# A change to a kernel

A Trainium2 kernel in raw Bass. Each change is traced through the code before it is run; then its result is given, and at the end why.

## The inputs

The reference program's inputs, by name, type and shape:

~~~text
L0_attn_x: float32 [8, 512, 128]
L0_attn_Wq: float32 [128, 128]
L0_attn_bq: float32 [128]
L0_attn_Wdown: float32 [128, 32]
L0_attn_bdown: float32 [32]
L0_attn_Wup: float32 [32, 256]
L0_attn_bup: float32 [256]
L0_attn_Wout: float32 [128, 128]
L0_attn_bout: float32 [128]
L0_ffn_w_gate: int32 [384, 128]
L0_ffn_w_up: int32 [384, 128]
L0_ffn_w_down: int32 [128, 384]
L1_attn_hormone_vectors: float32 [2, 64]
L1_attn_norm_w: float32 [128]
L1_attn_in_proj_w: float32 [128, 512]
L1_attn_conv_w: float32 [256, 4]
L1_attn_conv_b: float32 [256]
L1_attn_x_proj_w: float32 [256, 96]
L1_attn_dt_proj_w: float32 [64, 256]
L1_attn_dt_proj_b: float32 [256]
L1_attn_A_log: float32 [256, 16]
L1_attn_D: float32 [256]
L1_attn_out_proj_w: float32 [256, 128]
L1_ffn_Wg: float32 [128, 8]
L1_ffn_Ws1: float32 [128, 256]
L1_ffn_Ws3: float32 [128, 256]
L1_ffn_Ws2: float32 [256, 128]
L1_ffn_We1: float32 [8, 128, 256]
L1_ffn_We3: float32 [8, 128, 256]
L1_ffn_We2: float32 [8, 256, 128]
~~~

## The kernel

This version passes the check below. Parts that the changes do not touch are left out, as marked.

~~~python
from contextlib import ExitStack
import numpy as np
import concourse.bass as bass
from concourse import mybir
F32 = mybir.dt.float32
BF16 = mybir.dt.bfloat16
I32 = mybir.dt.int32
U32 = mybir.dt.uint32
ALU = mybir.AluOpType
ACT = mybir.ActivationFunctionType
AX = mybir.AxisListType
B, T, D = 8, 512, 128
# ... lines 13 to 162 left out
def layer0(nc, outer, left, right, io, moe, ident, norm_w, w_loaded, layer1_loads, hold, first, w, banks, begin):
# ... lines 164 to 505 left out
    def scalar(act):
# ... lines 507 to 552 left out
        def main(layer1):
# ... lines 554 to 560 left out
            for b in range(1, B + 2):
                new, old, pre, last, after = b <= B, 1 < b, b > 2, b == B, b == B + 1
# ... lines 563 to 596 left out
                if old:
# ... lines 598 to 604 left out
                if old:
# ... lines 606 to 608 left out
                if old:
# ... lines 610 to 629 left out
    def vector(dve):
# ... lines 631 to 823 left out
        def main(layer1):
# ... lines 825 to 837 left out
            for b in range(1, B + 2):
                new, old, pre, after = b <= B, 1 < b, b > 2, b == B + 1
# ... lines 840 to 864 left out
                if old:
# ... lines 866 to 875 left out
                if old:
# ... lines 877 to 889 left out
                if old:
# ... lines 891 to 906 left out
    def tensor(pe):
# ... lines 908 to 1036 left out
        def main(layer1):
# ... lines 1038 to 1046 left out
            for b in range(1, B + 2):
                new, old, pre, last, after = b <= B, 1 < b, b > 2, b == B, b == B + 1
# ... lines 1049 to 1054 left out
                if old:
# ... lines 1056 to 1079 left out
                if old:
# ... lines 1081 to 1088 left out
                    turn_scores(b, 1)
                if old:
                    spread_exp(b - 1, 4)
                    spread_exp(b - 1, 5)
                    sum_values(b - 1, 0)
                if new:
                    shift(b, 0)
                if old:
                    spread_exp(b - 1, 6)
                    spread_exp(b - 1, 7)
                if new:
                    shift(b, 1)
                if last:
                    layer1["x_proj"](1, 0)
                if after:
                    layer1["project_u"](2, 1, (2, 3))
                if old:
                    ffn_gate(b - 1, 0)
                    ffn_up(b - 1, 0)
                    spread_exp(b - 1, 8)
                    spread_exp(b - 1, 9)
                    sum_values(b - 1, 1)
                    ffn_gate(b - 1, 1)
                    spread_exp(b - 1, 10)
                    ffn_up(b - 1, 1)
                    if last:
                        layer1["dt_proj"](1, 0)
                    if after:
                        layer1["project_z"](2, 0)
                    spread_exp(b - 1, 11)
                    spread_exp(b - 1, 12)
                    ffn_gate(b - 1, 2)
                    spread_exp(b - 1, 13)
                    sum_values(b - 1, 2)
                    ffn_up(b - 1, 2)
                    if last:
                        layer1["dt_proj"](1, 1)
                    if after:
                        layer1["project_z"](2, 1)
                    spread_exp(b - 1, 14)
                    spread_exp(b - 1, 15)
                if new:
                    sum_exp(b)
                if old:
                    sum_values(b - 1, 3)
                    project_out(b - 1)
                if b + 2 <= B:
                    turn_x(b + 2)
                    latent(b + 2)
                if b == B - 1:
                    pe.wait_ge(w_loaded, 16 * (len(layer1_loads) + 1))
                    pe.wait_ge(begin["tapped"], 1)
                    pe.wait_ge(exp_done.sem, exp_done.at(b))
                    layer1["project_u"](1, 0, range(CONV))
                    layer1["project_u"](1, 1, range(CONV))
        def tail(k):
            if k == 3:
                pre_turn(B, 0)
            if k == 4:
                pre_turn(B, 1)
            if k == 5:
                gate_logits(B)
            if k == 9:
                ranks(1)
        return main, tail
    done = dict(x1=x1_done, scored=scored, route=route, sent=sent, xr_out=xr_out, xt2_out=xt2_out, ht2_out=ht2_out)
    return dict(sync=sync, gpsimd=gpsimd, scalar=scalar, vector=vector, tensor=tensor, done=done)
def layer1(nc, outer, left, right, io, moe, out, ident, w_loaded, n_loads, hold, first, w, banks, begin, before):
    def sb(name, shape, dt=F32):
        return left.enter_context(nc.sbuf_tensor(name, shape, dt))
    def early(name, shape, dt=F32):
        return right.enter_context(nc.sbuf_tensor(name, shape, dt, side="right"))
    def count(name, per, by=1):
        return Count(outer.enter_context(nc.semaphore(name)), per, by)
    NA = 12
    NR = 5
    NX = 6
    NO = 4
    NB = 3
    Q4 = 6
# ... lines 1169 to 1175 stand in the diff
    xt = early("y_xt", [128, 2, T])
    zr = early("zr", [128, ST, T])
    conv = early("conv", [128, 2, ST, T])
    xd = early("xd", [RDT + 2 * N, T])
    dtu = early("dtu", [128, 2, ST, T])
    ez, rz = dtu[:, 0], dtu[:, 1]
    az, wz = conv[:, 0], conv[:, 1]
    rest = wz
    part = early("y_part", [128, ST, 3, T], BF16)
    block_in = early("block_in", [96, NB, 4, T], BF16)
    by_row = slots[:].rearrange("p r c -> p (r c)")
    decays = [early("decays0", [128, 4 * T])[:], early("decays1", [128, 4 * T])[:], by_row[:, 0:4 * T], None, by_row[:, 4 * T:8 * T]]
    def quad(n):
        return n % 3 if n < Q4 else (n - Q4 + 3) % 4
    def home(n):
        return decays[4 if quad(n) == 3 and n >= QS else quad(n)]
    def use(n):
        return sum(quad(m) == quad(n) for m in range(n + 1))
    spread, a_neg, ht, wtap, ur = (first[n] for n in ("spread", "a_neg", "ht", "wtap", "ur"))
    sz, b_rep, c_rep = ([early(f"{n}0", [128, *shape]), None] for n, shape in (("sz", [ST, T]), ("b_rep", [T]), ("c_rep", [T])))
    xr = sb("y_xr", [128, B, TT, D])
    decays[3] = xr[:, B // 2:].rearrange("p b t d -> p (b t d)")
    yt = sb("yt", [128, ST, T])
    wm = sb("wm", [128, NR, 3 * FF1])
    xg = sb("xg", [128, NX, 2, D + 1])
    xgt = sb("xgt", [128, 2, 256])
    hs = sb("hs", [128, NA, T])
    y1 = sb("y1", [128, T])
    sg = sb("sg", [128, 2, T])
    g_in = sb("g_in", [128, 2, T])
    hid = sb("y_hid", [128, 2, T])
    os = sb("os", [128, NO, 2, D])
    u = [first["u0"], sb("u1", [128, ST, T])]
    sz[1], b_rep[1], c_rep[1] = sb("sz1", [128, ST, T]), sb("b_rep1", [128, T]), sb("c_rep1", [128, T])
    p_du, p_misc, p_o, p_g, p_u = (banks[n] for n in ("p_s_du", "p_k_misc", "p_acc_o", "p_a0_g", "p_a1_u"))
    p_y, p_acc = banks["p_eb_y_acc"][:, 0], banks["p_eb_y_acc"][:, 1]
    xr_in = [outer.enter_context(nc.semaphore(f"xr_in{i}")) for i in range(2)]
    xt_in = [count(f"xt_in{i}", 1, 16) for i in range(2)]
    ht_in = [count(f"ht_in{i}", 1, 16) for i in range(2)]
    bc_out = count("bc_out", 1, 16)
    bc_in = count("bc_in", 2, 16)
    (U0, U1, Z0, Z1, XD, DT0, DT1) = range(1, 8)
    prep_full = count("y_prep_full", DT1)
    prep_free = count("y_prep_free", DT1)
    begin["u_taken"] = prep_free
    z_done = count("z_done", 1)
    u_done = count("u_done", 2)
    sp_exp = count("sp_exp", 1)
    sp_one = count("sp_one", 1)
    sp_ln = count("sp_ln", 1)
    sp_step = count("sp_step", 2)
    dt_step = count("dt_step", 4)
    part1 = count("y_part1", 2)
    rest1 = count("y_rest1", 2)
    part2 = count("y_part2", 2)
    part3 = count("y_part3", 2)
    stacked = [count(f"y_stacked{i}", 3 * 4, 16) for i in range(ST)]
    dt_out = [count(f"dt_out{i}", 1, 16) for i in range(ST)]
    decays_in = [count(f"decays_in{i}", 1, 16) for i in range(4)]
    du_full = count("du_full", GROUPS)
    da_done = count("da_done", GROUPS)
    dbu_done = count("dbu_done", GROUPS)
    scanned = count("scanned", GROUPS)
    hc_done = count("hc_done", GROUPS // 2)
    hc_too = count("hc_too", len(BY_VECTOR))
    gathered = count("gathered", GROUPS // 4)
    y1_done = count("y1_done", ST)
    y_done = count("y_done", ST)
    acc_full = count("acc_full", ST)
    res_done = count("res_done", 1)
    g_full = count("g_full", 1)
    g_copied = count("g_copied", 1)
    hid_done = count("y_hid_done", 1)
    u_full = count("u_full", 1)
    half_done = count("half_done", 1)
    down_done = count("down_done", 1)
    wm_in = [count(f"wm_in{i}", 1, 16) for i in range(NR)]
    xg_in = [count(f"xg_in{i}", 1, 16) for i in range(NX)]
    xg_turned = count("xg_turned", 1)
    xg_copied = count("xg_copied", 1)
# ... lines 1256 to 1296 left out
    def sync(sp):
# ... lines 1298 to 1408 left out
        def batch(b, p, old, new, nxt, tail):
# ... lines 1410 to 1443 left out
                    if k in (20, 22, 23):
                        stack(b + 1, 0, (20, 22, 23).index(k))
                    if k in (25, 26, 27):
                        stack(b + 1, 1, k - 25)
                if b == 7 and k in (1, 2, 3, 4):
                    store(k)
                if b == B + 1 and k in (1, 2, 3, 9):
                    store(min(k, 4) + 4)
        def main(tail):
            sp.wait_ge(before["x1"].sem, before["x1"].at(B))
            hold(sp)
            load_decays(1, 2)
            schedule(batch, tail)
            sp.wait_ge(stored, 16 * B)
            for i in range(NO):
                sp.wait_ge(os_out[i].sem, os_out[i].at(2 * NTILE // NO))
        return dict(load_ht=load_ht, load_xt=load_xt, store_bc=store_bc, repeat_bc=repeat_bc, store_dt=store_dt, load_decays=load_decays,
                    stack=stack), main
    def gpsimd(pool):
        start(pool, [dt_step, hc_done, y_done, hid_done])
        def steps(b, p, s):
            if s == 0:
                pool.wait_ge(sp_step.sem, sp_step.at(b))
            pool.wait_ge(dt_out[s].sem, dt_out[s].at(b - 1))
            nc.gpsimd.tensor_tensor(dtu[:, 0, s], ez[:, s], rz[:, s], ALU.add).then_inc(dt_step.sem, 1)
            pool.wait_ge(dt_step.sem, dt_step.at(b, 2 * s + 1))
            if s == 0:
                pool.wait_ge(u_done.sem, u_done.at(b))
            nc.gpsimd.tensor_tensor(dtu[:, 1, s], dtu[:, 0, s], u[p][:, s], ALU.mult).then_inc(dt_step.sem, 1)
        def times_c(b, p, i):
            pool.wait_ge(scanned.sem, scanned.at(b, 2 * i + 2))
            if i == 0:
                pool.wait_ge(bc_in.sem, bc_in.at(b))
            n = (GROUPS * (b - 1) + 2 * i) % NA
            nc.gpsimd.tensor_tensor(hs[:, n:n + 2], hs[:, n:n + 2], c_rep[p][:].unsqueeze(1).to_broadcast([128, 2, T]), ALU.mult)\
                .then_inc(hc_done.sem, 1)
        def hidden(v):
            pool.wait_ge(half_done.sem, half_done.at(v))
            nc.gpsimd.tensor_tensor(hid[:, v % 2], hid[:, v % 2], g_in[:, v % 2], ALU.mult).then_inc(hid_done.sem, 1)
        def gate_y(b, p, s):
            pool.wait_ge(y1_done.sem, y1_done.at(b, s + 1))
            if s == 0:
                pool.wait_ge(acc_full.sem, acc_full.at(b - 1))
                pool.wait_ge(z_done.sem, z_done.at(b))
            nc.gpsimd.tensor_tensor(yt[:, s], y1[:], sz[p][:, s], ALU.mult).then_inc(y_done.sem, 1)
        def send(kk, t):
            if kk == 0 and t == 0:
                pool.wait_ge(before["route"].sem, before["route"].at(2))
                hold(pool)
            if kk == 1 and t == 0:
                pool.wait_ge(sent[0], 16 * GT)
                nc.gpsimd.tensor_copy(slots[:, GT:2 * GT, D], second[:, 1]).then_inc(second_set, 1)
                pool.wait_ge(second_set, 1)
                hold(pool)
            nc.gpsimd.indirect_dma_start(moe["rows"][1], bass.IndirectOffsetOnAxis(ap=position[:, 1, kk, t:t + 1], axis=0),
                                         slots[:, GT + t], None).then_inc(sent[kk], 16)
        def fetch(b, kk, t):
            grp, i = divmod(b - 1, 4)
            if t == 0:
                if kk:
                    pool.wait_ge(brought[b - 1][0], 16 * TT)
                else:
                    pool.wait_ge(xr_in[grp], 16)
                    for n in range(NO):
                        pool.wait_ge(os_out[n].sem, os_out[n].at((grp + 1) * NTILE // NO))
                    if b < B:
                        pool.wait_ge(res_done.sem, res_done.at(b))
                hold(pool)
            nc.gpsimd.indirect_dma_start(xr[:, b - 1, t], None, moe["sums"][grp],
                                         bass.IndirectOffsetOnAxis(ap=position[:, grp, kk, TT * i + t:TT * i + t + 1], axis=0),
                                         compute_op=ALU.add).then_inc(brought[b - 1][kk], 16)
        def batch(b, p, old, new, nxt, tail):
            q = 1 - p
            for k in range(GROUPS):
                if tail:
                    tail(k)
                turn = GROUPS * (b - 1) + k - 14
                if 0 <= turn < 4 * GT and turn % 2 == 0:
                    send(*divmod(turn // 2, GT))
                if nxt and k in (16, 18):
                    steps(b + 1, q, (k - 16) // 2)
                for _, _, j, v in due(b, k, "hidden"):
                    hidden(v)
                if old and k == 0:
                    times_c(b - 1, q, GROUPS // 2 - 1)
                if new and k and k % 2 == 0 and not (b == B and k // 2 - 1 in BY_VECTOR):
                    times_c(b, p, k // 2 - 1)
                if old and k == 5:
                    gate_y(b - 1, q, 1)
                if new and k == 21:
                    gate_y(b, p, 0)
                if (b, k) in bring:
                    fetch(*bring[b, k])
        def main(tail):
            schedule(batch, tail)
            for kk in range(2):
                pool.wait_ge(before["sent"][kk], 16 * GT)
                pool.wait_ge(sent[kk], 16 * GT)
        return dict(steps=steps), main
    def scalar(act):
        start(act, [prep_free, z_done, u_done, sp_exp, sp_one, sp_ln, part1, part2, da_done, g_copied, xg_copied, os_done])
        def copy_out(b, n, to, rows=slice(0, 128), func=ACT.Copy, **how):
            act.wait_ge(prep_full.sem, prep_full.at(b, n))
            nc.scalar.activation(to, bank(b, n)[rows, :], func, **how).then_inc(prep_free.sem, 1)
        def convolved(b, s):
            act.wait_ge(u_done.sem, u_done.at(b - 1, s + 1))
            copy_out(b, U0 + s, ur[:, s], func=ACT.Identity, bias=w["conv_b"][:, s:s + 1])
        def gated(b, s):
            act.wait_ge(z_done.sem, z_done.at(b - 1))
            copy_out(b, Z0 + s, zr[:, s])
        def silu_u(b, p):
            act.wait_ge(prep_free.sem, prep_free.at(b, U1))
            act.wait_ge(y1_done.sem, y1_done.at(b - 2))
            for s in range(ST):
                nc.scalar.activation(u[p][:, s], ur[:, s], ACT.Silu).then_inc(u_done.sem, 1)
        def silu_z(b, p):
            act.wait_ge(prep_free.sem, prep_free.at(b, Z1))
            act.wait_ge(y_done.sem, y_done.at(b - 2))
            nc.scalar.activation(sz[p][:], zr[:], ACT.Silu).then_inc(z_done.sem, 1)
        def copy_xd(b):
            act.wait_ge(bc_out.sem, bc_out.at(b - 1))
            copy_out(b, XD, xd[:], slice(0, RDT + 2 * N))
        def dt_in(b, s):
            act.wait_ge(prep_full.sem, prep_full.at(b, DT0 + s))
            if s == 0:
                act.wait_ge(part3.sem, part3.at(b - 1))
            nc.scalar.activation(rz[:, s], p_misc[:], ACT.Relu, bias=w["dt_b"][:, s:s + 1])
            nc.scalar.activation(az[:, s], p_misc[:], ACT.Abs, bias=w["dt_b"][:, s:s + 1]).then_inc(prep_free.sem, 1)
        def exp_z(b):
            act.wait_ge(prep_free.sem, prep_free.at(b, DT1))
            for s in range(ST):
                act.wait_ge(dt_out[s].sem, dt_out[s].at(b - 1))
            nc.scalar.activation(ez, az, ACT.Exp, scale=-1.0).then_inc(sp_exp.sem, 1)
        def one_more(b):
            act.wait_ge(sp_exp.sem, sp_exp.at(b))
            act.wait_ge(part3.sem, part3.at(b - 1))
            nc.scalar.activation(wz, ez, ACT.Copy, bias=1.0).then_inc(sp_one.sem, 1)
        def log_in(b):
            act.wait_ge(sp_one.sem, sp_one.at(b))
            nc.scalar.activation(az, wz, ACT.Ln).then_inc(sp_ln.sem, 1)
        def first_part(b, s):
            act.wait_ge(dt_step.sem, dt_step.at(b, 2 * s + 2))
            act.wait_ge(stacked[s].sem, stacked[s].at(b - 1))
            nc.scalar.activation(part[:, s, 0], dtu[:, 1, s], ACT.Copy).then_inc(part1.sem, 1)
        def second_part(b, s):
            act.wait_ge(rest1.sem, rest1.at(b, s + 1))
            nc.scalar.activation(part[:, s, 1], rest[:, s], ACT.Copy).then_inc(part2.sem, 1)
        def decay(b, k):
            s, j, i = order[k]
            g = 16 * s + 4 * j + i
            n = 8 * (b - 1) + k // 4
            if b == 1 and k == 0:
                act.wait_ge(begin["negated"], 1)
            if k % 4 == 0:
                act.wait_ge(decays_in[quad(n)].sem, decays_in[quad(n)].at(use(n)))
            decay_of = home(n)[:, bass.ts(j, T)]
            nc.scalar.activation(decay_of, decay_of, ACT.Exp, scale=a_neg[:, g:g + 1]).then_inc(da_done.sem, 1)
        def copy_xg(j):
            act.wait_ge(xg_turned.sem, xg_turned.at(j + 1))
            if j >= 2:
                act.wait_ge(u_full.sem, u_full.at(tile_unit[j - 2]))
            nc.scalar.activation(xgt[:, j % 2], p_g[:, 0:256], ACT.Copy).then_inc(xg_copied.sem, 1)
        def copy_g(v, j):
            act.wait_ge(g_full.sem, g_full.at(v))
            act.wait_ge(hid_done.sem, hid_done.at(v - 2))
            nc.scalar.activation(g_in[:, v % 2], p_g[:], ACT.Copy, scale=1.0 / 6.0 if j is None else 1.0)
            nc.scalar.activation(sg[:, v % 2], p_g[:], ACT.Tanh, scale=0.5).then_inc(g_copied.sem, 1)
# ... lines 1611 to 1616 left out
        def batch(b, p, old, new, nxt, tail):
# ... lines 1618 to 1661 left out
    def vector(dve):
# ... lines 1663 to 1715 left out
        def batch(b, p, old, new, nxt, tail):
            q = 1 - p
            for k in range(GROUPS):
# ... lines 1719 to 1721 left out
                if b == B and k % 2 and k // 2 in BY_VECTOR:
# ... lines 1723 to 1727 left out
                if old and k == 4:
                    skip(b - 1, q, 1)
                if old and k == (15 if nxt else 11):
# ... lines 1731 to 1746 left out
    def tensor(pe):
# ... lines 1748 to 1783 left out
        def gather_y(b, q):
            if b == B:
                of_vector = sum(i < 2 * q + 2 for i in BY_VECTOR)
# ... lines 1787 to 1851 left out
        def batch(b, p, old, new, nxt, tail):
            q = 1 - p
            for k in range(GROUPS):
# ... lines 1855 to 1882 left out
                if old and k == 2:
                    gather_y(b - 1, GROUPS // 4 - 1)
                if old and k == (13 if nxt else 9):
# ... lines 1886 to 1942 left out
~~~

## The check

Each version is built for the chip and then run in the instruction-level simulator with its race detector on. The run must end, and the outputs must be finite and agree with the reference within bounds. A version can fail by a data race, a semaphore race, a deadlock, NaN or inf, wrong values, a read of memory that it has not written, or a refusal by the build. The simulator fills memory that was never written with NaN and refuses most reads of bytes that still belong to an earlier tile. The race detector takes semaphore waits and drains, with what follows from them, as order. Queue order serves between TensorE's matmuls and transposes, except in the row-tile case below; on another engine it does not order a compute instruction's write after an earlier compute instruction's read, whatever the distance. It also counts as data races, when nothing orders them, two engines on one PSUM bank and 32-partition quadrant, reads included; two matmuls from different row tiles of one tiling mode into one bank and quadrant; and two Pool instructions in which different Q7 cores both read or both write the same 16 partitions, the cores being counted from each operand's start partition. A wait on an engine's compute instruction covers its earlier compute instructions. Most reads of SBUF or PSUM bytes last written under another tensor's name are refused, padding included.

## Change 1, to the kernel above

~~~diff
--- before.py
+++ after.py
@@ -1169,7 +1169,7 @@
     QS = 30
     AHEAD = 3
     PAIRS = 5
-    BY_VECTOR = (2, 5, 8, 11, 14)
+    BY_VECTOR = (3, 6, 9, 12, 15)
     SEG = GROUPS // ST
     TAPS = {14: (0, (0,)), 16: (0, (1,)), 17: (0, (2,)), 18: (0, (3,)), 20: (1, (0, 1)), 21: (1, (2,)), 22: (1, (3,))}
     shared, position, tile_expert, slots, second = w["shared"], moe["position"], moe["tile_expert"], moe["slots"], moe["second"]
~~~

### Trace

1. The diff has one hunk. `BY_VECTOR` goes from `(2, 5, 8, 11, 14)` to `(3, 6, 9, 12, 15)`, still five entries. It touches the choice of engine for the in-place products on `hs` in batch B = 8, the semaphores `hc_done` and `hc_too`, and the split `of_vector` in `gather_y`. No shape, bank or buffer size changes.

2. The range of pair indices comes first. `n = 8 * (b - 1) + k // 4` in `decay` gives 8 quads of 4 per batch, so GROUPS = 32 and GROUPS // 2 = 16. Pairs therefore run 0..15. The old tuple stopped at 14. The new one contains 15, the last pair.

3. `hc_too = count("hc_too", len(BY_VECTOR))` stays at five per batch. On the vector side, `if b == B and k % 2 and k // 2 in BY_VECTOR:` fired at k = 5, 11, 17, 23, 29 and now fires at k = 7, 13, 19, 25, 31. The body (1723 to 1727) is left out. The guard shows that the vector engine takes pair 15 at k = 31 of batch 8.

4. On Pool, does the skip match? `if new and k and k % 2 == 0 and not (b == B and k // 2 - 1 in BY_VECTOR): times_c(b, p, k // 2 - 1)`. First trip k = 2 gives pair 0, done by Pool. Then k = 8 gives pair 3, skipped, and k = 14 gives pair 6, skipped. Pairs 9 (k = 20) and 12 (k = 26) are skipped too. The last trip k = 30 gives pair 14, now done by Pool. Pairs 3, 6, 9 and 12 each have exactly one owner.

5. Pair 15 never passes through that guard, since k = 32 does not exist. It is issued in the next batch by `if old and k == 0: times_c(b - 1, q, GROUPS // 2 - 1)`, which has no BY_VECTOR test. At b = 9, `new` is off but `old` is on (other lines serve `b == B + 1`), so Pool runs `times_c(8, q, 15)` as well.

6. Both engines now take pair 15 of batch 8. Pool's slot is n = (32·7 + 30) % 12 = 254 % 12 = 2, and its instruction reads and writes `hs[:, 2:4]`. Under the naming used everywhere, the vector branch covers the same pair and the same two slots.

7. Does any wait order the two? `times_c` waits `scanned.at(8, 32)`, which marks the scans of groups 30 and 31. The vector product has to follow those scans, so a wait on them does not cover it. `bc_in` is waited only at i == 0. `times_c` has no wait on `hc_too`. A `hidden(v)` issued just before on Pool waits `half_done`; whether one is due at (9, 0), and where that increment stands relative to the vector product, is in left-out lines. This pair alone thus might be ordered by accident.

8. The reader settles it independently. `gather_y(b, q)` for b == B computes `of_vector = sum(i < 2 * q + 2 for i in BY_VECTOR)`. At q = 1 it is 1 (pair 3). At q = 7, called from `if old and k == 2: gather_y(b - 1, GROUPS // 4 - 1)`, the bound is 16 and `of_vector` is 5, leaving 16 − 5 = 11 products for Pool. The exact wait lines are left out, but this count is what the split provides for.

9. Increments of `hc_done` in batch 8: before, pairs 0..15 without five made 11. Now pairs 0..14 without 3, 6, 9, 12 make 11, and pair 15 adds a twelfth. The eleventh comes from pair 14 at k = 30, so a wait for 11 Pool products is satisfied without the extra one. TensorE can then read `hs[:, 2:4]` while Pool rewrites it. The `half_done` doubt in step 7 does not close this one, because it orders nothing between the extra product and the gather.

10. Could the count hang instead? Both semaphores reach at least their targets (5 and 11), and the extra increment only overshoots. All of `hc_done` comes from Pool in order, so nothing is starved. Operands and engines are of the kind used before, so no build refusal appears.

11. If everything happened to be ordered, C would be applied twice to pair 15 and the values of batch 8 would be wrong. The detector, however, meets the unordered access first: Pool's in-place product against the vector product, and against the gather's read. The other four moved pairs look consistent. The forecast is a data race on `hs` at the end of batch 8, with wrong values ranked behind it.

Verdict before the run: it fails with a data race (chance of passing: 3 in 100).

### Result

The version failed with a data race.

~~~text
RaceCondition: Single-core race (core 0)
READ(hs) without proper synchronization with prior op WRITE(hs) which is DVE instruction #1283, but this READ is only synchronized with DVE instructions through #1282.
Prior Instruction I-8599 : DVE TensorTensor wait:S[scanned]>=320 out=[dt.float32@hs_set+1024:[[6144, 128], [1, 1024]]] in=[dt.float32@hs_set+1024:[[6144, 128], [1, 1024]], dt.float32@c_rep1_set:[[512, 128], [0, 2], [1, 512]]] op=AluOpType.mult  update:S[hc_too]++1
Current Instruction I-3775 :  PL TensorTensor wait:S[scanned]>=320 out=[dt.float32@hs_set+1024:[[6144, 128], [1, 1024]]] in=[dt.float32@hs_set+1024:[[6144, 128], [1, 1024]], dt.float32@c_rep1_set:[[512, 128], [0, 2], [1, 512]]] op=AluOpType.mult  update:S[hc_done]++1
~~~

## Trying a fix

Steps 5 and 6 found this. DVE #1283, which updates `hc_too`, and the Pool product, which updates `hc_done`, both wait `scanned`>=320 and rewrite `hs` from 1024, slots 2 and 3. The `k == 0` call needs the BY_VECTOR test for batch B; no other printed owner test lacks it.

~~~diff
--- before.py
+++ after.py
@@ -1525,5 +1525,5 @@
                 for _, _, j, v in due(b, k, "hidden"):
                     hidden(v)
-                if old and k == 0:
+                if old and k == 0 and not (b - 1 == B and GROUPS // 2 - 1 in BY_VECTOR):
                     times_c(b - 1, q, GROUPS // 2 - 1)
                 if new and k and k % 2 == 0 and not (b == B and k // 2 - 1 in BY_VECTOR):
~~~

Pair 15 of batch 8 now has the vector engine as its only owner, and Pool makes the 11 products that `of_vector` leaves to it. Earlier batches keep their sixteenth Pool product. The risk is a left-out wait that counts all of `hc_done` after batch 8, or one that leans on Pool having waited for the last scans. The kernel before the change already made only 11 products there, so a count fault is unlikely. Chance of passing: 88 in 100.

The patched version passed the check.

The run confirms that one owner for pair 15 removes the race, and that no left-out wait needed a twelfth Pool product in batch 8; the patched version was not run on a chip. This is a cure: it drops the surplus instruction, adds no wait and keeps all five entries of the new tuple. Ending the tuple at 14 should also leave one owner per pair, but that was not run and would take back that part of the change.

## Why change 1 failed

One product on a slot needs one owner, and two accesses of which one is a write need an order between them. A shared wait orders each instruction after the scans, not one after the other. That an unordered access is a race is the check's rule. Under the old tuple the vector engine never took pair 15, so Pool was its sole owner.

The Trainium skill's architecture overview also calls unsynced concurrent access to one memory a real hazard. By the code, a chip would be harmed: even in sequence, C is applied twice. Not run on a chip.

The trace in hindsight. The forecast was right, and steps 5 and 6 decided it. Recounted: Pool's own guard leaves pairs 0, 1, 2, 4, 5, 7, 8, 10, 11, 13, 14, which is 11, and pair 15 makes twelve.

The result settles step 7's doubt, that `hidden` might order the pair by accident: it does not. Step 3 took the vector body from its guard, and the message confirms it. Step 9's race with the gather rests on waits left out and stays likely, not shown. The patched version has neither that extra product nor the double factor of step 11.

To carry over. When a change moves work items between two engines through a shared index list, check every place that issues an item, above all a last item carried into the next iteration outside the guarded loop, for the same membership test.
